# Feed-forward token-shift difference moved into the `tm` buffer with reordered mixing and gating waits, plus a half-slot shift of the attention output matmul and its evacuation

A Trainium2 kernel in raw Bass, reviewed for correctness before it was run.

## The reference

~~~python
import numpy as np
import jax
import jax.numpy as jnp
def _softmax(x, axis=-1):
    return jax.nn.softmax(x, axis=axis)
def _gelu(x):
    return jax.nn.gelu(x, approximate=True)
def _silu(x):
    return jax.nn.silu(x)
def _sigmoid(x):
    return jax.nn.sigmoid(x)
def _layernorm(x, axis=-1, eps=1e-05):
    m = jnp.mean(x, axis=axis, keepdims=True)
    v = jnp.var(x, axis=axis, keepdims=True)
    return (x - m) / jnp.sqrt(v + eps)
def _scatter_add(tgt, idx, src, axis=0):
    return tgt.at[idx].add(src)
def _segment_sum(src, seg, n):
    return jax.ops.segment_sum(src, seg, n)
kernel_name = 'mk_hybrid_d1_jaxref_r4_33d7ad'
def setup_inputs(seed: int=0):
    np.random.seed(seed)
    _w = jnp.asarray
    def _L0_attn_a_setup():
        import jax, jax.numpy as jnp
        import numpy as np
        H = 16
        def _pairwise_l2(pos):
            sq = jnp.sum((pos[:, :, None, :] - pos[:, None, :, :]) ** 2, axis=-1)
            safe = jnp.where(sq > 0, sq, 1.0)
            return jnp.where(sq > 0, jnp.sqrt(safe), 0.0)
        key = jax.random.key(seed)
        ks = jax.random.split(key, 12)
        B, S, D = (2, 512, 256)
        init = lambda k, shape: jax.random.normal(k, shape, dtype=jnp.float32) * 0.02
        return {'x': jax.random.normal(ks[0], (B, S, D), dtype=jnp.float32), 'wq': init(ks[1], (D, D)), 'bq': init(ks[2], (D,)), 'wk': init(ks[3], (D, D)), 'bk': init(ks[4], (D,)), 'wv': init(ks[5], (D, D)), 'bv': init(ks[6], (D,)), 'wo': init(ks[7], (D, D)), 'bo': init(ks[8], (D,)), 'w3d': init(ks[9], (3, D)), 'b3d': init(ks[10], (3,))}
    _L0_attn_a_in = _L0_attn_a_setup()
    def _L0_attn_b_setup():
        import jax, jax.numpy as jnp
        import numpy as np
        import math
        EMBED_DIM = 256
        N_HEADS = 16
        HEAD_DIM = EMBED_DIM // N_HEADS
        B, N = (2, 512)
        key = jax.random.key(seed)
        k1, k2, k3 = jax.random.split(key, 3)
        x = jax.random.normal(k1, (B, N, EMBED_DIM), dtype=jnp.float32)
        bound = 1.0 / math.sqrt(EMBED_DIM)
        Wkqv = jax.random.uniform(k2, (N_HEADS, EMBED_DIM, 3 * HEAD_DIM), dtype=jnp.float32, minval=-bound, maxval=bound)
        bkqv = jax.random.uniform(k3, (N_HEADS, 3 * HEAD_DIM), dtype=jnp.float32, minval=-bound, maxval=bound)
        return {'x': x, 'Wkqv': Wkqv, 'bkqv': bkqv}
    _L0_attn_b_in = _L0_attn_b_setup()
    def _L0_ffn_setup():
        import jax, jax.numpy as jnp
        import numpy as np
        DIM = 256
        def _reference_tuple_inner(x, W_r, W_k, W_v, mu_r, mu_k):
            B, T, C = x.shape
            x_prev = jnp.concatenate([jnp.zeros((B, 1, C), x.dtype), x[:, :-1, :]], axis=1)
            xr = mu_r * x + (1.0 - mu_r) * x_prev
            xk = mu_k * x + (1.0 - mu_k) * x_prev
            r = jax.nn.sigmoid(jnp.einsum('btc,dc->btd', xr, W_r))
            k = jnp.einsum('btc,dc->btd', xk, W_k)
            k_act = jnp.square(jax.nn.relu(k))
            out = r * jnp.einsum('btc,dc->btd', k_act, W_v)
            new_state = x[:, -1, :]
            return (out, new_state)
        key = jax.random.key(seed)
        ks = jax.random.split(key, 6)
        B, T, C = (8, 512, DIM)
        x = jax.random.normal(ks[0], (B, T, C), dtype=jnp.float32)
        s = 1.0 / np.sqrt(C)
        W_r = jax.random.uniform(ks[1], (C, C), jnp.float32, -s, s)
        W_k = jax.random.uniform(ks[2], (C, C), jnp.float32, -s, s)
        W_v = jax.random.uniform(ks[3], (C, C), jnp.float32, -s, s)
        mu_r = jax.random.uniform(ks[4], (C,), jnp.float32)
        mu_k = jax.random.uniform(ks[5], (C,), jnp.float32)
        return {'x': x, 'W_r': W_r, 'W_k': W_k, 'W_v': W_v, 'mu_r': mu_r, 'mu_k': mu_k}
    _L0_ffn_in = _L0_ffn_setup()
    _d = {'L0_attn_a_x': _L0_attn_a_in['x'], 'L0_attn_a_wq': _L0_attn_a_in['wq'], 'L0_attn_a_bq': _L0_attn_a_in['bq'], 'L0_attn_a_wk': _L0_attn_a_in['wk'], 'L0_attn_a_bk': _L0_attn_a_in['bk'], 'L0_attn_a_wv': _L0_attn_a_in['wv'], 'L0_attn_a_bv': _L0_attn_a_in['bv'], 'L0_attn_a_wo': _L0_attn_a_in['wo'], 'L0_attn_a_bo': _L0_attn_a_in['bo'], 'L0_attn_a_w3d': _L0_attn_a_in['w3d'], 'L0_attn_a_b3d': _L0_attn_a_in['b3d'], 'L0_attn_b_Wkqv': _L0_attn_b_in['Wkqv'], 'L0_attn_b_bkqv': _L0_attn_b_in['bkqv'], 'L0_ffn_W_r': _L0_ffn_in['W_r'], 'L0_ffn_W_k': _L0_ffn_in['W_k'], 'L0_ffn_W_v': _L0_ffn_in['W_v'], 'L0_ffn_mu_r': _L0_ffn_in['mu_r'], 'L0_ffn_mu_k': _L0_ffn_in['mu_k']}
    _x0 = _d['L0_attn_a_x']
    _d['L0_attn_a_x'] = jax.random.normal(jax.random.fold_in(jax.random.key(seed), 1), (8, 1024, 256), dtype=_x0.dtype)
    del _x0
    return _d
def reference(L0_attn_a_x, L0_attn_a_wq, L0_attn_a_bq, L0_attn_a_wk, L0_attn_a_bk, L0_attn_a_wv, L0_attn_a_bv, L0_attn_a_wo, L0_attn_a_bo, L0_attn_a_w3d, L0_attn_a_b3d, L0_attn_b_Wkqv, L0_attn_b_bkqv, L0_ffn_W_r, L0_ffn_W_k, L0_ffn_W_v, L0_ffn_mu_r, L0_ffn_mu_k):
    def _L0_attn_a_ref(x, wq, bq, wk, bk, wv, bv, wo, bo, w3d, b3d):
        import jax, jax.numpy as jnp
        import numpy as np
        H = 16
        def _pairwise_l2(pos):
            sq = jnp.sum((pos[:, :, None, :] - pos[:, None, :, :]) ** 2, axis=-1)
            safe = jnp.where(sq > 0, sq, 1.0)
            return jnp.where(sq > 0, jnp.sqrt(safe), 0.0)
        B, S, D = x.shape
        hd = D // H
        scale = 1.0 / hd ** 0.5
        V = (x @ wv.T + bv).reshape(B, S, H, hd).transpose(0, 2, 1, 3)
        pos = x @ w3d.T + b3d
        dist = _pairwise_l2(pos)
        scores = -dist[:, None, :, :] * scale
        causal = jnp.triu(jnp.ones((S, S), dtype=bool), k=1)
        scores = jnp.where(causal[None, None], -jnp.inf, scores)
        attn = jax.nn.softmax(scores, axis=-1)
        attn = jnp.nan_to_num(attn, nan=0.0)
        out = jnp.einsum('bhqk,bhkd->bhqd', attn, V)
        out = out.transpose(0, 2, 1, 3).reshape(B, S, D)
        return out @ wo.T + bo
    def _L0_attn_b_ref(x, Wkqv, bkqv):
        import jax, jax.numpy as jnp
        import numpy as np
        import math
        EMBED_DIM = 256
        N_HEADS = 16
        HEAD_DIM = EMBED_DIM // N_HEADS
        B, N = (2, 512)
        Bx, Nx, D = x.shape
        hd = Wkqv.shape[-1] // 3
        proj = jnp.einsum('bnd,hdf->bhnf', x, Wkqv) + bkqv[None, :, None, :]
        k, q, v = jnp.split(proj, 3, axis=-1)
        scores = jnp.einsum('bhqd,bhkd->bhqk', q, k) / math.sqrt(hd)
        causal = jnp.tril(jnp.ones((Nx, Nx), dtype=bool))
        scores = jnp.where(causal[None, None, :, :], scores, -jnp.inf)
        attn = jax.nn.softmax(scores, axis=-1)
        out = jnp.einsum('bhqk,bhkd->bhqd', attn, v)
        return out.transpose(0, 2, 1, 3).reshape(Bx, Nx, D)
    def _L0_ffn_ref(x, W_r, W_k, W_v, mu_r, mu_k):
        import jax, jax.numpy as jnp
        import numpy as np
        DIM = 256
        def _reference_tuple_inner(x, W_r, W_k, W_v, mu_r, mu_k):
            B, T, C = x.shape
            x_prev = jnp.concatenate([jnp.zeros((B, 1, C), x.dtype), x[:, :-1, :]], axis=1)
            xr = mu_r * x + (1.0 - mu_r) * x_prev
            xk = mu_k * x + (1.0 - mu_k) * x_prev
            r = jax.nn.sigmoid(jnp.einsum('btc,dc->btd', xr, W_r))
            k = jnp.einsum('btc,dc->btd', xk, W_k)
            k_act = jnp.square(jax.nn.relu(k))
            out = r * jnp.einsum('btc,dc->btd', k_act, W_v)
            new_state = x[:, -1, :]
            return (out, new_state)
        return _reference_tuple_inner(x, W_r, W_k, W_v, mu_r, mu_k)[0]
    x = L0_attn_a_x
    x = x + _L0_attn_a_ref(_layernorm(x, axis=-1), L0_attn_a_wq, L0_attn_a_bq, L0_attn_a_wk, L0_attn_a_bk, L0_attn_a_wv, L0_attn_a_bv, L0_attn_a_wo, L0_attn_a_bo, L0_attn_a_w3d, L0_attn_a_b3d)
    x = x + _L0_ffn_ref(_layernorm(x, axis=-1), L0_ffn_W_r, L0_ffn_W_k, L0_ffn_W_v, L0_ffn_mu_r, L0_ffn_mu_k)
    x = x + _L0_attn_b_ref(_layernorm(x, axis=-1), L0_attn_b_Wkqv, L0_attn_b_bkqv)
    x = x + _L0_ffn_ref(_layernorm(x, axis=-1), L0_ffn_W_r, L0_ffn_W_k, L0_ffn_W_v, L0_ffn_mu_r, L0_ffn_mu_k)
    return x
_drawn_inputs = setup_inputs
def setup_inputs(seed=0):
    import zlib
    import numpy as np
    out = dict(_drawn_inputs(seed))
    spreads = {}
    factors = {'L0_attn_a_wv': 5.183,
     'L0_attn_a_bv': 7.687,
     'L0_attn_a_wo': 4.174,
     'L0_attn_a_w3d': 8.0,
     'L0_attn_a_b3d': 64.0,
     'L0_ffn_mu_r': 3.232,
     'L0_attn_a_bo': 2.727}
    for name, (base, spread) in spreads.items():
        noise = np.random.default_rng([zlib.crc32(name.encode()), seed]).standard_normal(out[name].shape)
        drawn = base * np.exp(spread * noise) if base else spread * noise
        out[name] = jnp.asarray(drawn.astype(out[name].dtype))
    for name, factor in factors.items():
        out[name] = (out[name] * factor).astype(out[name].dtype)
    return out
~~~

## The kernel before

This version passed the check below.

Parts that the change does not touch are left out, as marked.

~~~python
from contextlib import ExitStack
import concourse.bass as bass
from concourse import mybir
F32 = mybir.dt.float32
BF16 = mybir.dt.bfloat16
ALU = mybir.AluOpType
ACT = mybir.ActivationFunctionType
AX = mybir.AxisListType
P = 128
B, S, C = 8, 1024, 256
H, HD = 16, 16
NT = S // P
NC = C // P
HALF = S // 2
TPH = HALF // P
GH = 4
NG = H // GH
H8 = P // HD
NHT = H // H8
EPS = 1e-5
SCALE = HD ** -0.5
TINY = 1e-30
LOWEST = -3.0e38
VC = C + 4
POS, ONE = C, C + 3
VW = HD + 1
HI, MID, LO = 0, 1, 2
K_SLOTS = (HI, MID, LO, HI, MID, HI)
Q_SLOTS = (HI, HI, HI, MID, MID, LO)
KROWS = HD * len(K_SLOTS)
SROWS = KROWS + 2
EXP_BANKS = 3
STACKS = 3
STACK_OF = (0, 1, 2, 0)
STACK_LOADS = (2, 1, 1)
STACK_NTH = (0, 0, 0, 1)
N_STACK_DMA = 9
KEY_PIECES = [(kt, P * kt, HALF) for kt in range(TPH)] + \
             [(kt, max(HALF, P * kt), S) for kt in range(NT)]
DIAGONAL = [q0 == P * kt for kt, q0, _ in KEY_PIECES]
NTH_DIAGONAL = [sum(DIAGONAL[:m]) for m in range(len(KEY_PIECES))]
QUERY_PIECES = [(i, 0, P * (i + 1)) for i in range(TPH)] + \
               [(i, 0, HALF) for i in range(TPH, NT)] + \
               [(i, HALF, P * (i + 1)) for i in range(TPH, NT)]
NP = len(KEY_PIECES)
assert NP == len(QUERY_PIECES) == 12
LEAD = NP + 2
SLOTS = NG * NP + LEAD + 3
DENSE = 2 * LEAD
BACK = 2 * (LEAD + (NG - 1) * NP + 6) + 1
P1_AT = [sum(S - P * j for j in range(kt)) for kt in range(NT)]
P1_COLS = sum(S - P * j for j in range(NT))
def bass_hybrid(nc, x, wq, bq, wk, bk, wv, bv, wo, bo, w3d, b3d, wkqv, bkqv, w_r, w_k, w_v,
                mu_r, mu_k, out):
    parts_dram = nc.dram_tensor("parts_dram", [B, 2, NHT, 3, HD, H8, S], BF16, kind="Internal").ap()
    nc.disable_value_cache = True
    with ExitStack() as ctx:
        def sb(name, shape, dt=F32):
            return ctx.enter_context(nc.sbuf_tensor(name, shape, dt))
        def psum(name):
            return ctx.enter_context(nc.psum_tensor(name, [P, HALF], F32))
        def sem(name):
            return ctx.enter_context(nc.semaphore(name))
        side = [psum(f"side{k}") for k in range(2)]
        max_bank = [psum(f"max_bank{k}") for k in range(2)]
        exp_bank = [psum(f"exp_bank{k}") for k in range(EXP_BANKS)]
        o_bank = psum("o_bank")
        ident = sb("ident", [P, P])
        identb = sb("identb", [P, P], BF16)
        mask = sb("mask", [P, HALF])
        wvp = sb("wvp", [P, NC, C + 3])
        bias_vp = sb("bias_vp", [P, C + 3])
        wrT = sb("wrT", [P, NC, C])
        wkT = sb("wkT", [P, NC, C])
        wvT = sb("wvT", [P, NC, C])
        wkq = sb("wkq", [P, NC, 2, NHT, HD, H8])
        wv3 = sb("wv3", [P, NC, H, HD])
        bv3 = sb("bv3", [P, H, HD])
        cols = sb("cols", [P, 10])
        BV, MUR, MUK, BKQ = 0, 2, 4, 6
        xa = sb("xa", [P, NT, C])
        xb = sb("xb", [P, NT, C])
        xha = sb("xha", [P, TPH, C])
        xhb = sb("xhb", [P, TPH, C])
        xta = sb("xta", [P, NC, S])
        xtb = sb("xtb", [P, NC, 1 + S])
        st = sb("st", [P, TPH, 6])
        mv = sb("mv", [P, TPH, 2])
        var_eps = sb("var_eps", [P, TPH])
        rstd = sb("rstd", [P, TPH])
        minus_half = sb("minus_half", [P, TPH])
        vp = sb("vp", [P, NT, VC])
        neg_pos = sb("neg_pos", [P, NT, 3])
        pb = sb("pb", [P, 3, S])
        sq = sb("sq", [P, 2, 3, HALF])
        p1 = sb("p1", [P, P1_COLS])
        rinv1 = sb("rinv1", [P, NT])
        xr, xk, ka = (pb[:, k, :].rearrange("p (c n) -> p c n", c=NC) for k in range(3))
        kr = sq[:, 0, 0:2, :]
        th = sq[:, 1, 0:2, :].rearrange("p a (b c) -> p (a b) c", c=C)
        tm = sb("tm", [P, TPH, C])
        x32 = sb("x32", [P, 2, HALF])
        parts = sb("parts", [P, 2, 3, HALF], BF16)
        v3 = sb("v3", [P, NT, H, VW])
        ks = [sb(f"ks{r}", [SROWS, GH, S], BF16) for r in range(STACKS)]
        qs = [sb(f"qs{r}", [SROWS, GH, S], BF16) for r in range(STACKS)]
        piece_max = sb("piece_max", [P, GH, NP])
        neg_max = sb("neg_max", [P, 2, GH, NT], BF16)
        neg_maxT = sb("neg_maxT", [GH * NT, 2, P], BF16)
        pt = sb("pt", [P, 2, GH, HALF])
        ot = sb("ot", [P, 2, HALF])
        rsum = sb("rsum", [P, TPH, GH])
        on = sb("on", [P, TPH, GH, HD])
        raw = pt[:, :, :, :].rearrange("p a b n -> p (a b n)")[:, 0:5 * NC * C].rearrange(
            "p (w a n) -> p w a n", w=5, a=NC)
        raw3d = ot[0:3, 0, 0:C]
        raw_kqv = p1[:, 0:NC * H * 48].rearrange("p (a h f) -> p a h f", a=NC, h=H)
# ... lines 118 to 120 left out
        bkq_row = rows[:, 3 * C + H * 48:3 * C + H * 48 + 2 * C].rearrange(
            "p (q t d h) -> p q t d h", q=2, t=NHT, d=HD)
        bo_all = tm[:, 0, :]
        bv_wide = tm[:, 1, :].rearrange("p (a n) -> p a n", a=NC)
        raw_loaded, rows_loaded, cleared, consts_ready, rows_ready, bv_spread, weights_ready = (
            sem(n) for n in ("raw_loaded", "rows_loaded", "cleared", "consts_ready", "rows_ready",
# ... lines 127 to 131 left out
        STAGES = ("att1", "ffn2", "proj3", "ffn4")
# ... lines 133 to 135 left out
        tr_full = {s: sem(f"{s}_tr_full") for s in STAGES}
        xt_ready = {s: sem(f"{s}_xt_ready") for s in STAGES}
        v1_full, vp_ready, neg_ready, pb_full, pb_ready = (
            sem(n) for n in ("v1_full", "vp_ready", "neg_ready", "pb_full", "pb_ready"))
# ... lines 140 to 142 left out
        FF = ("ffn2", "ffn4")
# ... lines 144 to 164 left out
        def summed_after(p):
            return [t for t in range(NT) if (t if t < TPH else TPH + t) == p - 2]
        def normaliser(s, src, dst, n, ready):
            dve = nc.vector
            def statistics(h):
# ... lines 170 to 188 left out
            return statistics, apply
        def dve_normalise(s, src, dst, n, ready):
            statistics, apply = normaliser(s, src, dst, n, ready)
            statistics(0)
# ... lines 193 to 199 left out
            yield
        def dve_att1(n):
            dve = nc.vector
            def loaded(h):
# ... lines 204 to 213 left out
            def distance(p):
# ... lines 215 to 218 left out
                dve.scalar_tensor_tensor(out=sq[:, p % 2, 0, 0:w], in0=sq[:, p % 2, 0, 0:w],
                                         scalar=TINY, in1=sq[:, p % 2, 2, 0:w],
                                         op0=ALU.max, op1=ALU.add).then_inc(dist2_ready, 1)
            def residual(t):
                dve.wait_ge(pv1_full, 8 * n + t + 1)
                dve.reciprocal(rinv1[:, t:t + 1], side[t % 2][:, ONE:ONE + 1]).then_inc(rinv_done, 1)
                dve.wait_ge(rinv_done, 8 * n + t + 1)
                dve.scalar_tensor_tensor(out=xa[:, t, :], in0=side[t % 2][:, 0:C],
                                         scalar=rinv1[:, t:t + 1], in1=xa[:, t, :],
                                         op0=ALU.mult, op1=ALU.add).then_inc(x1_done, 1)
            yield from dve_normalise("att1", xa, xha, n, loaded)
            yield
            values(0)
# ... lines 232 to 240 left out
            values(6)
            values(7)
            negate(1)
            yield
            yield
            yield
            yield
            for p in range(NP + 2):
                yield
                for t in summed_after(p):
                    residual(t)
                yield
                if p < NP:
                    distance(p)
                yield
        def dve_ffn(s, src, n, previous, half=None):
            dve = nc.vector
            def ready(h):
                if s == "ffn2":
                    dve.wait_ge(x1_done, 8 * n + TPH * (h + 1))
                else:
                    dve.wait_ge(xb_added, 8 * n + 2 * (NG - 1) + h + 1)
            def mix(h):
                dve.wait_ge(diff_done[s], 2 * n + h + 1)
                if h == 1:
                    dve.wait_ge(r_full[s], 4 * n + 2)
                before = xtb[:, :, HALF * h:HALF * h + HALF]
                for dst, mu, done in ((xr, MUR, xr_ready), (xk, MUK, xk_ready)):
                    for c in range(NC):
                        last = dve.scalar_tensor_tensor(
                            out=dst[:, c, :], in0=xk[:, c, :], scalar=cols[:, mu + c:mu + c + 1],
                            in1=before[:, c, :], op0=ALU.mult, op1=ALU.add)
                    last.then_inc(done[s], 1)
            def gate(h, j):
                if j == 0 and h == 0:
                    dve.wait_ge(*previous)
                elif j == 0:
                    dve.wait_ge(x_added[s], 2 * n + 1)
                dve.wait_ge(th_ready[s], 4 * n + 2 * h + j + 1)
                dve.wait_ge(v_full[s], 4 * n + 2 * h + j + 1)
                dve.tensor_tensor(tm[:, 2 * j:2 * j + 2, :], th[:, 2 * j:2 * j + 2, :],
                                  side[j][:, :].rearrange("p (t c) -> p t c", c=C),
                                  ALU.mult).then_inc(tm_ready[s], 1)
            if half is not None:
                statistics, apply = normaliser(s, src, xhb, n, ready)
                statistics(half)
                yield
                apply(half)
                yield
                yield
                mix(half)
                yield
                for _ in range(4):
                    yield
                gate(half, 0)
                yield
                gate(half, 1)
                yield
                yield
                return
            yield from dve_normalise(s, src, xhb, n, ready)
            mix(0)
            yield
            for _ in range(4):
                yield
            gate(0, 0)
            yield
            gate(0, 1)
            mix(1)
            yield
            for _ in range(4):
                yield
            gate(1, 0)
            yield
            gate(1, 1)
            yield
        def dve_proj3(n):
            dve = nc.vector
            def ready(h):
                dve.wait_ge(x_added["ffn2"], 2 * n + h + 1)
            def split(j):
                r = j % 2
                if j >= 2:
                    dve.wait_ge(part_stored[r], 64 * n + 16 * (j // 2))
                else:
                    dve.wait_ge(part_stored[r], 64 * n)
                dve.wait_ge(x32_ready, 8 * n + j + 1)
                dve.tensor_copy(parts[:, r, HI, :], x32[:, r, :]).then_inc(hi_done, 1)
                dve.wait_ge(hi_done, 8 * n + j + 1)
                dve.tensor_tensor(x32[:, r, :], x32[:, r, :], parts[:, r, HI, :],
                                  ALU.subtract).then_inc(rest_done, 1)
                dve.wait_ge(rest_done, 8 * n + j + 1)
                dve.tensor_copy(parts[:, r, MID, :], x32[:, r, :]).then_inc(mid_done, 1)
            yield from dve_normalise("proj3", xa, xha, n, ready)
            yield
            yield
# ... lines 337 to 340 left out
        def dve_values3(n):
# ... lines 342 to 349 left out
            yield
        def act_transposed(s, dst, off, n, h):
            for c in range(NC):
                nc.scalar.wait_ge(tr_full[s], 4 * n + 2 * h + c + 1)
                nc.scalar.activation(dst[:, c, off + HALF * h:off + HALF * (h + 1)], side[c][:, :],
                                     ACT.Copy).then_inc(xt_ready[s], 1)
        def act_att1(n):
            act = nc.scalar
# ... lines 358 to 362 left out
            def square(p, c):
# ... lines 364 to 367 left out
                if c == 0:
                    act.wait_ge(neg_ready, 2 * n + kt // TPH + 1)
                    act.wait_ge(pb_ready, 6 * n + (3 if q1 <= HALF else 6))
                    act.wait_ge(p1_exp, NP * n + max(0, p - 1))
                mm = act.activation(sq[:, p % 2, c, 0:w], pb[:, c, q0:q1], ACT.Square,
                                    bias=neg_pos[:, kt, c:c + 1])
# ... lines 374 to 377 left out
            def transform(p, k):
# ... lines 379 to 390 left out
                else:
                    if p == 0:
                        act.wait_ge(pv1_full, 8 * n)
                    act.wait_ge(dist_done, NP * n + p + 1)
                    act.activation(p1[:, at:at + w], d, ACT.Exp, scale=-SCALE).then_inc(p1_exp, 1)
            yield
            yield
# ... lines 398 to 414 left out
            for p in range(NP + 2):
# ... lines 416 to 423 left out
                yield
        def act_ffn(s, n, half=None):
            act = nc.scalar
            def relu_k(h, j):
                act.wait_ge(k_full[s], 4 * n + 2 * h + j + 1)
                if h == 1:
                    act.wait_ge(ka_ready[s], 4 * n + j + 1)
                act.activation(kr[:, j, :], side[j][:, :], ACT.Relu).then_inc(kr_ready[s], 1)
            def sigmoid(h, j, k):
                job = 4 * n + 2 * h + j + 1
                r = th[:, 2 * j:2 * j + 2, :]
                if k == 0:
                    if h == 1:
                        act.wait_ge(tm_ready[s], 4 * n + j + 1)
                    act.wait_ge(r_full[s], job)
                    act.activation(r, side[j][:, :].rearrange("p (t c) -> p t c", c=C),
                                   ACT.Exp, scale=-1.0).then_inc(rexp_done[s], 1)
# ... lines 441 to 470 left out
        def act_proj3(n):
# ... lines 472 to 479 left out
            for j in range(8):
                kq, ht = (j // NHT) % 2, j % NHT
                act.wait_ge(kq_full, 8 * n + j + 1)
                if j >= 2:
                    act.wait_ge(lo_done, 8 * n + j - 1)
                else:
                    act.wait_ge(lo_done, 8 * n)
                act.activation(x32[:, j % 2, :], side[j % 2][:, :], ACT.Identity,
                               bias=cols[:, BKQ + 2 * kq + ht:BKQ + 2 * kq + ht + 1]).then_inc(x32_ready, 1)
                yield
            yield
# ... lines 491 to 495 left out
        def pool_att1(n):
            pool = nc.gpsimd
            def select(p):
                kt, q0, _ = KEY_PIECES[p]
                if not DIAGONAL[p]:
                    return
                block = p1[:, P1_AT[kt]:P1_AT[kt] + P]
                pool.wait_ge(p1_exp, NP * n + p + 1).then_inc(p1_seen, 1)
# ... lines 504 to 509 left out
                yield
            for p in range(NP + 2):
                if p >= 2:
                    select(p - 2)
                yield
                if p < NP:
                    w = KEY_PIECES[p][2] - KEY_PIECES[p][1]
                    pool.wait_ge(sq_ready, NP * n + p + 1)
                    pool.tensor_tensor(sq[:, p % 2, 0, 0:w], sq[:, p % 2, 0, 0:w],
                                       sq[:, p % 2, 1, 0:w], ALU.add).then_inc(sum_ready, 1)
                yield
                yield
        def pool_ffn(s, src, n, half=None):
            pool = nc.gpsimd
            def difference(h):
                pool.wait_ge(xt_ready[s], 4 * n + 2 * h + 2)
                if h == 1:
                    pool.wait_ge(k_full[s], 4 * n + 2)
                lo = HALF * h
                pool.tensor_tensor(xk[:, :, :], xtb[:, :, 1 + lo:1 + lo + HALF], xtb[:, :, lo:lo + HALF],
                                   ALU.subtract).then_inc(diff_done[s], 1)
            def square_k(h, j):
                pool.wait_ge(kr_ready[s], 4 * n + 2 * h + j + 1)
                pool.tensor_tensor(ka[:, j, :], kr[:, j, :], kr[:, j, :],
                                   ALU.mult).then_inc(ka_ready[s], 1)
            def add(h):
                pool.wait_ge(tm_ready[s], 4 * n + 2 * h + 2)
                x_half = src[:, TPH * h:TPH * (h + 1), :]
                pool.tensor_tensor(x_half, x_half, tm[:, :, :], ALU.add).then_inc(x_added[s], 1)
            if half is not None:
                pool_rstd(s, n, half)
                yield
                yield
                difference(half)
                yield
                yield
                yield
                square_k(half, 0)
                yield
                square_k(half, 1)
                yield
                yield
                yield
                yield
                add(half)
                yield
                return
            pool_rstd(s, n, 0)
            yield
# ... lines 559 to 583 left out
        def pool_proj3(n):
# ... lines 585 to 592 left out
            for j in range(8):
                nc.gpsimd.wait_ge(mid_done, 8 * n + j + 1)
                nc.gpsimd.tensor_tensor(parts[:, j % 2, LO, :], x32[:, j % 2, :], parts[:, j % 2, MID, :],
                                        ALU.subtract).then_inc(lo_done, 1)
                yield
            yield
# ... lines 599 to 623 left out
        def sp_copy(n, h):
            nc.sync.wait_ge(x_added["ffn2"], 2 * n + h + 1)
            if not (isinstance(n, int) and n == 0):
                nc.sync.wait_ge(out_stored[h], 16 * n)
            nc.sync.dma_start(xb[:, TPH * h:TPH * (h + 1), :], xa[:, TPH * h:TPH * (h + 1), :]
                              ).then_inc(xb_copied[h], 16)
        def sp_store(n, h):
            nc.sync.wait_ge(x_added["ffn4"], 2 * n + h + 1)
            nc.sync.dma_start(out_tok[n][:, TPH * h:TPH * (h + 1), :], xb[:, TPH * h:TPH * (h + 1), :]
                              ).then_inc(out_stored[h], 16)
        def sp_stack(n, g):
# ... lines 635 to 638 left out
            elif not (isinstance(n, int) and n == 0):
                nc.sync.wait_ge(s_full, GH * NP * (NG * (n - 1) + (NG if g == 0 else g + 1)))
            for k in range(2):
                nc.sync.wait_ge(part_stored[k], 64 * n + 64)
# ... lines 643 to 654 left out
        def side_job(k, taken, value):
# ... lines 656 to 658 left out
            return side[k]
        def pe_transposed(s, src, n, h):
            nc.tensor.wait_ge(xh_ready[s], 2 * n + h + 1)
            for c in range(NC):
# ... lines 663 to 667 left out
        def pe_att1(n):
            pe = nc.tensor
            def values(t):
                if t % TPH == 0:
                    pe.wait_ge(xt_ready["att1"], 4 * n + 2 * (t // TPH) + 2)
                bank = side_job(t % 2, vp_ready, 8 * n + t + 1)
                for c in range(NC):
# ... lines 675 to 710 left out
            for p in range(NP + 2):
# ... lines 712 to 715 left out
                yield
        def pe_ffn(s, n, half=None):
            pe = nc.tensor
            def keys(h, j):
                pe.wait_ge(xk_ready[s], 2 * n + h + 1)
                bank = side_job(j, kr_ready[s], 4 * n + 2 * h + j + 1)
                for c in range(NC):
                    mm = pe.matmul(bank[:, :], wkT[:, c, P * j:P * (j + 1)], xk[:, c, :],
                                   start=(c == 0), stop=(c == NC - 1))
                mm.then_inc(k_full[s], 1)
            def pair(h, j, lhs, rhs, full, taken):
                bank = side_job(j, taken, 4 * n + 2 * h + j + 1)
# ... lines 728 to 733 left out
            def receptance(h, j):
                pe.wait_ge(xr_ready[s], 2 * n + h + 1)
                pair(h, j, xr, wrT, r_full[s], rexp_done[s])
            def values(h, j):
# ... lines 738 to 754 left out
        def pe_proj3(n):
# ... lines 756 to 763 left out
            for j in range(8):
                h, kq, ht = j // 4, (j // NHT) % 2, j % NHT
                pe.wait_ge(xt_ready["proj3"], 4 * n + 2 * h + 2)
                bank = side_job(j % 2, x32_ready, 8 * n + j + 1)
                for c in range(NC):
                    mm = pe.matmul(bank[:, :], wkq[:, c, kq, ht, :, :], xta[:, c, HALF * h:HALF * (h + 1)],
                                   start=(c == 0), stop=(c == NC - 1))
                mm.then_inc(kq_full, 1)
# ... lines 772 to 774 left out
        def pe_values3(n):
            for j in range(4):
                bank = side_job(j % 2, v3_ready, 4 * n + j + 1)
                for t in range(2):
                    at = P * (2 * j + t)
                    for c in range(NC):
                        mm = nc.tensor.matmul(bank[:, C * t:C * (t + 1)], xta[:, c, at:at + P],
                                              wv3[:, c, :, :], start=(c == 0), stop=(c == NC - 1))
                mm.then_inc(v3_full, 1)
            yield
        def negmax_group(t, s):
            g, late = divmod(t - NP, NP)
            return g if s == 1 and late == 0 and 0 <= g < NG else None
        def output_group(t, s, h):
            g, late = divmod(t - LEAD - (NP + 2 if h else TPH + 2), NP)
            return g if s == 0 and late == 0 and 0 <= g < NG else None
        def pe_att3(i, t, s):
            pe = nc.tensor
            heads = range(2 * s, 2 * s + 2)
            e = t - LEAD
            if t < NG * NP and s == 0 and t % NP == 0:
                g = t // NP
                r = STACK_OF[g]
                pe.wait_ge(stack_ready[r], 16 * N_STACK_DMA * (STACK_LOADS[r] * i + STACK_NTH[g] + 1))
            if 0 <= e < NG * NP and s == 0 and e % NP == 0:
                pe.wait_ge(crow_ready, 32 * (NG * i + e // NP + 1))
            for j in heads:
                if t < NG * NP:
                    g, m = divmod(t, NP)
                    tile, k0, k1 = QUERY_PIECES[m]
                    r = STACK_OF[g]
                    k = GH * t + j
                    pe.wait_ge(max_free, GH * NG * NP * i + max(0, k - 1))
                    pe.matmul(max_bank[k % 2][:, 0:k1 - k0], qs[r][0:KROWS, j, P * tile:P * (tile + 1)],
                              ks[r][0:KROWS, j, k0:k1], start=True, stop=True).then_inc(max_full, 1)
                if 0 <= e < NG * NP:
                    g, m = divmod(e, NP)
                    kt, q0, q1 = KEY_PIECES[m]
                    r = STACK_OF[g]
                    k = GH * e + j
                    pe.wait_ge(exp_done, GH * NG * NP * i + max(0, k + 1 - EXP_BANKS))
                    pe.matmul(exp_bank[k % EXP_BANKS][:, 0:q1 - q0], ks[r][:, j, P * kt:P * (kt + 1)],
                              qs[r][:, j, q0:q1], start=True, stop=True).then_inc(s_full, 1)
            if s == 0 and 1 <= e <= NG * NP:
                g, m = divmod(e - 1, NP)
                kt, q0, q1 = KEY_PIECES[m]
                h = 0 if m < TPH else 1
                pe.wait_ge(exp_done, GH * (NG * NP * i + e))
                if DIAGONAL[m]:
                    pe.wait_ge(sel_done, NG * NT * i + NT * g + NTH_DIAGONAL[m] + 1)
                if kt == 0:
                    pe.wait_ge(ot_ready, 8 * i + 2 * g + h)
                for j in range(GH):
                    mm = pe.matmul(o_bank[32 * j:32 * j + VW, q0 - HALF * h:q1 - HALF * h],
                                   v3[:, kt, GH * g + j, :], pt[:, (e - 1) % 2, j, 0:q1 - q0],
                                   start=(kt == 0), stop=(q1 - q0 == P), skip_group_check=True)
                mm.then_inc(pv_done, 1)
        def pe_rows3(i, t, s):
            pe = nc.tensor
            g = negmax_group(t, s)
            if g is not None:
                pe.wait_ge(negmax_ready, NG * i + g + 1)
                bank = side_job(g % 2, negmaxT_ready, NG * i + g + 1)[:, :].bitcast(BF16)
# ... lines 838 to 841 left out
            for h in range(2):
                g = output_group(t, s, h)
                if g is not None:
                    pe.wait_ge(ot_ready, 8 * i + 2 * g + h + 1)
                    bank = side_job(h, on_ready, 8 * i + 2 * g + h + 1)
                    for q in range(TPH):
                        mm = pe.transpose(bank[:, P * q:P * (q + 1)], ot[:, h, P * q:P * (q + 1)], ident[:, :])
                    mm.then_inc(on_full, 1)
        def act_att3(i, t, s):
            act = nc.scalar
            e = t - LEAD
            if 0 <= e < NG * NP:
                m = e % NP
                kt, q0, q1 = KEY_PIECES[m]
                if s == 0:
                    act.wait_ge(pv_done, NG * NP * i + max(0, e - 1))
                for j in range(2 * s, 2 * s + 2):
                    k = GH * e + j
                    act.wait_ge(s_full, GH * NG * NP * i + k + 1)
                    act.activation(pt[:, e % 2, j, 0:q1 - q0], exp_bank[k % EXP_BANKS][:, 0:q1 - q0], ACT.Exp,
                                   scale=SCALE).then_inc(exp_done, 1)
            if s == 0:
                return
            for h, at in ((0, TPH), (1, NP)):
                if e >= at and (e - at) % NP == 0 and (e - at) // NP < NG:
                    g = (e - at) // NP
                    act.wait_ge(pv_done, NG * NP * i + NP * g + (TPH if h == 0 else NP))
                    act.wait_ge(on_full, 8 * i + max(0, 2 * g + h - 1))
                    act.activation(ot[:, h, :], o_bank[:, :], ACT.Copy).then_inc(ot_ready, 1)
        def dve_att3(i, t, s):
            dve = nc.vector
            if t < NG * NP:
                g, m = divmod(t, NP)
                tile, k0, k1 = QUERY_PIECES[m]
                w = k1 - k0
                if m == 0 and s == 0:
                    dve.wait_ge(negmax_ready, NG * i + g)
                for j in range(2 * s, 2 * s + 2):
                    k = GH * t + j
                    dve.wait_ge(max_full, GH * NG * NP * i + k + 1).then_inc(scores_seen, 1)
                    if k1 == P * (tile + 1):
                        dve.tensor_tensor_reduce(max_bank[k % 2][:, 0:w], max_bank[k % 2][:, 0:w],
                                                 mask[:, HALF - w:HALF], 1.0, LOWEST, ALU.add, ALU.max,
                                                 piece_max[:, j, m:m + 1]).then_inc(max_free, 1)
                    else:
                        dve.tensor_reduce(piece_max[:, j, m:m + 1], max_bank[k % 2][:, 0:w], AX.X,
                                          ALU.max).then_inc(max_free, 1)
                if m == NP - 1 and s == 1:
                    base = 2 * (NG * i + g)
                    dve.wait_ge(max_free, GH * (NG * NP * i + t + 1))
                    dve.tensor_tensor(piece_max[:, :, TPH:NT], piece_max[:, :, TPH:NT],
                                      piece_max[:, :, NT:NP], ALU.max).then_inc(c_step, 1)
                    dve.wait_ge(c_step, base + 1)
                    dve.tensor_scalar(neg_max[:, 0, :, :], piece_max[:, :, 0:NT], -1.0, None,
                                      ALU.mult).then_inc(c_step, 1)
                    dve.wait_ge(c_step, base + 2)
                    dve.scalar_tensor_tensor(out=neg_max[:, 1, :, :], in0=piece_max[:, :, 0:NT],
                                             scalar=-1.0, in1=neg_max[:, 0, :, :], op0=ALU.mult,
                                             op1=ALU.subtract).then_inc(negmax_ready, 1)
        def dve_rows3(i, t, s):
            dve = nc.vector
            g = negmax_group(t, s)
            if g is not None:
                dve.wait_ge(negmaxT_full, NG * i + g + 1)
                dve.wait_ge(crow_ready, 32 * (NG * i + g))
# ... lines 907 to 910 left out
            for h in range(2):
                g = output_group(t, s, h)
                if g is not None:
                    n = 8 * i + 2 * g + h
                    dve.wait_ge(on_full, n + 1)
# ... lines 916 to 923 left out
        def pool_att3(i, t, s):
            pool = nc.gpsimd
            e = t - LEAD
            if s == 1 and 0 <= e < NG * NP and DIAGONAL[e % NP]:
                block = pt[:, e % 2, :, 0:P]
                pool.wait_ge(exp_done, GH * (NG * NP * i + e + 1)).then_inc(exp_seen, 1)
# ... lines 930 to 941 left out
        def sp_rows3(i, t, s):
# ... lines 943 to 949 left out
            if t == LEAD + NP and s == 0:
                sp_stack(i, 3)
        def chain(*stages):
            for stage in stages:
                yield from stage
# ... lines 955 to 978 left out
        N_BEFORE = N_ATT1 + N_FFN + N_PROJ3
        N_LAST = 2
        def schedule(eng, att, rows, before, first, ffn4, last, enter=None):
            def attend(i, chunks, front):
                attend_with(att, rows, i, chunks, front, N_HALF_FFN, enter is not None)
# ... lines 984 to 998 left out
        def nothing(n):
            yield
        def idle(n):
            for _ in range(N_LAST):
                yield
        def no_ffn(n, half=None):
            for _ in range(N_FFN if half is None else N_HALF_FFN):
                yield
# ... lines 1007 to 1045 left out
        def _(pool):
# ... lines 1047 to 1056 left out
            pool.memset(minus_half[:, :], -0.5).then_inc(consts_ready, 1)
            pool.memset(xtb[:, :, 0:1], 0.0).then_inc(consts_ready, 1)
            pool.memset(vp[:, :, ONE:ONE + 1], 1.0).then_inc(consts_ready, 1)
            pool.memset(v3[:, :, :, HD:VW], 1.0).then_inc(consts_ready, 1)
            pool.wait_ge(consts_ready, 7)
            for r in range(STACKS):
                pool.memset(ks[r][KROWS:SROWS, :, :], 1.0).then_inc(consts_ready, 1)
            def before(n):
                return chain(pool_att1(n), pool_ffn("ffn2", xa, n), pool_proj3(n))
# ... lines 1066 to 1077 left out
        def _(dve):
# ... lines 1079 to 1092 left out
            job = 0
            for dst in (wvp, wrT, wkT, wvT):
                for a in range(NC):
                    dve.wait_ge(setup_full, job + 1)
                    dve.tensor_copy(dst[:, a, 0:C], side[job % 2][:, 0:C]).then_inc(setup_taken, 1)
                    job += 1
            dve.wait_ge(setup_full, job + 1)
            dve.tensor_copy(cols[:, :], side[job % 2][:, 0:10]).then_inc(setup_taken, 1)
            job += 1
            dve.memset(bv_wide, 1.0).then_inc(bv_spread, 1)
            dve.wait_ge(setup_taken, job)
            dve.wait_ge(bv_spread, 1)
            for a in range(NC):
                dve.tensor_scalar(bv_wide[:, a, :], bv_wide[:, a, :], cols[:, BV + a:BV + a + 1], None,
                                  ALU.mult).then_inc(bv_spread, 1)
            dve.wait_ge(setup_full, job + 1)
            dve.tensor_copy(wvp[:, :, C:C + 3],
                            side[job % 2][:, 0:3 * NC].rearrange("p (a k) -> p a k", a=NC)
                            ).then_inc(setup_taken, 1)
            job += 1
            dve.wait_ge(setup_full, job + 1)
            dve.tensor_tensor(bias_vp[:, 0:C], side[job % 2][:, 0:C], bo_all, ALU.add).then_inc(setup_taken, 1)
            job += 1
            dve.wait_ge(setup_full, job + 2)
            for a in range(NC):
                dve.tensor_copy(wvp[:, a, 0:C], side[job % 2][:, 0:C]).then_inc(setup_taken, 1)
                job += 1
            dve.memset(rinv1[:, :], 0.0).then_inc(weights_ready, 1)
            dve.wait_ge(weights_ready, 1)
            dve.wait_ge(consts_ready, 7 + STACKS)
            def before_ffn2(n):
                if isinstance(n, int) and n < 2:
                    return x_added["ffn2"], 2 * n
                return x_added["ffn4"], 2 * (n - 1)
            def before_ffn4(n):
                if isinstance(n, int) and n == B - 1:
                    return x_added["ffn4"], 2 * n
                return x_added["ffn2"], 2 * (n + 2)
            def before(n):
                return chain(dve_att1(n), dve_ffn("ffn2", xa, n, before_ffn2(n)), dve_proj3(n))
            schedule(dve, dve_att3, dve_rows3, before, dve_values3,
                     lambda n, h: dve_ffn("ffn4", xb, n, before_ffn4(n), h), idle)
        @block.tensor
        def _(pe):
            pe.wait_ge(consts_ready, 7 + STACKS)
            pe.wait_ge(raw_loaded, 16 * 8)
            pe.wait_ge(rows_loaded, 16 * 7)
            pe.wait_ge(rows_ready, 2)
            jobs = [0]
            def setup_job():
                jobs[0] += 1
                return side_job((jobs[0] - 1) % 2, setup_taken, jobs[0])
            for k in (1, 2, 3, 4):
                for c in range(NC):
                    bank = setup_job()
                    for a in range(NC):
                        mm = pe.transpose(bank[:, P * a:P * (a + 1)], raw[:, k, a, P * c:P * (c + 1)], ident[:, :])
# ... lines 1150 to 1178 left out
_INS = ['L0_attn_a_x', 'L0_attn_a_wq', 'L0_attn_a_bq', 'L0_attn_a_wk', 'L0_attn_a_bk', 'L0_attn_a_wv',
# ... lines 1180 to 1182 left out
_OUTS = [((B, S, C), 'float32')]
def kernel(**inputs):
# ... lines 1185 to 1190 left out
    for name in _INS:
        a = _np.ascontiguousarray(inputs[name])
        arrays[f"in_{name}_dram"] = a
        args.append(nc.dram_tensor(f"in_{name}_dram", a.shape, _mybir.dt.from_np(a.dtype), kind="ExternalInput").ap())
    for i, (shape, dtype) in enumerate(_OUTS):
        dt = _mybir.dt.from_np(_np.dtype(dtype))
        args.append(nc.dram_tensor(f"out_{i}_dram", shape, dt, kind="ExternalOutput").ap())
# ... lines 1198 to 1201 left out
~~~

## The change

The token-shift difference gets its own storage as a view of `tm`, so GPSIMD no longer has to wait until the key matmuls release `xk`. It is produced one channel chunk at a time, and `xk` is mixed before `xr`, so the key matmuls can start earlier. The second half of the unsplit feed-forward is mixed before the first half's gate, and the gate's waits on earlier additions give way to a wait on the mixing itself. In the last attention, the value matmul moves to the second half of a slot and the copy of its accumulator to the first half of the next, which gives the exponentials and selections more slack.

~~~diff
--- before.py
+++ after.py
@@ -28,9 +28,9 @@
 K_SLOTS = (HI, MID, LO, HI, MID, HI)
 Q_SLOTS = (HI, HI, HI, MID, MID, LO)
 KROWS = HD * len(K_SLOTS)
 SROWS = KROWS + 2
-EXP_BANKS = 3
+MAX_BANKS, EXP_BANKS = 2, 3
 STACKS = 3
 STACK_OF = (0, 1, 2, 0)
 STACK_LOADS = (2, 1, 1)
 STACK_NTH = (0, 0, 0, 1)
@@ -61,9 +61,9 @@
             return ctx.enter_context(nc.psum_tensor(name, [P, HALF], F32))
         def sem(name):
             return ctx.enter_context(nc.semaphore(name))
         side = [psum(f"side{k}") for k in range(2)]
-        max_bank = [psum(f"max_bank{k}") for k in range(2)]
+        max_bank = [psum(f"max_bank{k}") for k in range(MAX_BANKS)]
         exp_bank = [psum(f"exp_bank{k}") for k in range(EXP_BANKS)]
         o_bank = psum("o_bank")
         ident = sb("ident", [P, P])
         identb = sb("identb", [P, P], BF16)
@@ -98,8 +98,9 @@
         xr, xk, ka = (pb[:, k, :].rearrange("p (c n) -> p c n", c=NC) for k in range(3))
         kr = sq[:, 0, 0:2, :]
         th = sq[:, 1, 0:2, :].rearrange("p a (b c) -> p (a b) c", c=C)
         tm = sb("tm", [P, TPH, C])
+        diff = tm[:, :, :].rearrange("p a b -> p (a b)").rearrange("p (c n) -> p c n", c=NC)
         x32 = sb("x32", [P, 2, HALF])
         parts = sb("parts", [P, 2, 3, HALF], BF16)
         v3 = sb("v3", [P, NT, H, VW])
         ks = [sb(f"ks{r}", [SROWS, GH, S], BF16) for r in range(STACKS)]
@@ -252,31 +253,31 @@
                 yield
                 if p < NP:
                     distance(p)
                 yield
-        def dve_ffn(s, src, n, previous, half=None):
+        def dve_ffn(s, src, n, half=None):
             dve = nc.vector
             def ready(h):
                 if s == "ffn2":
                     dve.wait_ge(x1_done, 8 * n + TPH * (h + 1))
                 else:
                     dve.wait_ge(xb_added, 8 * n + 2 * (NG - 1) + h + 1)
             def mix(h):
-                dve.wait_ge(diff_done[s], 2 * n + h + 1)
-                if h == 1:
-                    dve.wait_ge(r_full[s], 4 * n + 2)
                 before = xtb[:, :, HALF * h:HALF * h + HALF]
-                for dst, mu, done in ((xr, MUR, xr_ready), (xk, MUK, xk_ready)):
+                for dst, mu, done in ((xk, MUK, xk_ready), (xr, MUR, xr_ready)):
+                    if h == 1:
+                        dve.wait_ge((k_full if dst is xk else r_full)[s], 4 * n + 2)
                     for c in range(NC):
+                        if dst is xk:
+                            dve.wait_ge(diff_done[s], 4 * n + 2 * h + c + 1)
                         last = dve.scalar_tensor_tensor(
-                            out=dst[:, c, :], in0=xk[:, c, :], scalar=cols[:, mu + c:mu + c + 1],
+                            out=dst[:, c, :], in0=diff[:, c, :], scalar=cols[:, mu + c:mu + c + 1],
                             in1=before[:, c, :], op0=ALU.mult, op1=ALU.add)
                     last.then_inc(done[s], 1)
             def gate(h, j):
-                if j == 0 and h == 0:
-                    dve.wait_ge(*previous)
-                elif j == 0:
-                    dve.wait_ge(x_added[s], 2 * n + 1)
+                if j == 0:
+                    mixed = h + 1 if half is not None or h == 1 else 2
+                    dve.wait_ge(xr_ready[s], 2 * n + mixed)
                 dve.wait_ge(th_ready[s], 4 * n + 2 * h + j + 1)
                 dve.wait_ge(v_full[s], 4 * n + 2 * h + j + 1)
                 dve.tensor_tensor(tm[:, 2 * j:2 * j + 2, :], th[:, 2 * j:2 * j + 2, :],
                                   side[j][:, :].rearrange("p (t c) -> p t c", c=C),
@@ -302,12 +303,12 @@
             mix(0)
             yield
             for _ in range(4):
                 yield
+            mix(1)
             gate(0, 0)
             yield
             gate(0, 1)
-            mix(1)
             yield
             for _ in range(4):
                 yield
             gate(1, 0)
@@ -521,14 +522,13 @@
                 yield
         def pool_ffn(s, src, n, half=None):
             pool = nc.gpsimd
             def difference(h):
-                pool.wait_ge(xt_ready[s], 4 * n + 2 * h + 2)
-                if h == 1:
-                    pool.wait_ge(k_full[s], 4 * n + 2)
-                lo = HALF * h
-                pool.tensor_tensor(xk[:, :, :], xtb[:, :, 1 + lo:1 + lo + HALF], xtb[:, :, lo:lo + HALF],
-                                   ALU.subtract).then_inc(diff_done[s], 1)
+                for c in range(NC):
+                    pool.wait_ge(xt_ready[s], 4 * n + 2 * h + c + 1)
+                    pool.tensor_tensor(diff[:, c, :], xtb[:, c, 1 + HALF * h:1 + HALF * (h + 1)],
+                                       xtb[:, c, HALF * h:HALF * (h + 1)],
+                                       ALU.subtract).then_inc(diff_done[s], 1)
             def square_k(h, j):
                 pool.wait_ge(kr_ready[s], 4 * n + 2 * h + j + 1)
                 pool.tensor_tensor(ka[:, j, :], kr[:, j, :], kr[:, j, :],
                                    ALU.mult).then_inc(ka_ready[s], 1)
@@ -803,10 +803,10 @@
                     g, m = divmod(t, NP)
                     tile, k0, k1 = QUERY_PIECES[m]
                     r = STACK_OF[g]
                     k = GH * t + j
-                    pe.wait_ge(max_free, GH * NG * NP * i + max(0, k - 1))
-                    pe.matmul(max_bank[k % 2][:, 0:k1 - k0], qs[r][0:KROWS, j, P * tile:P * (tile + 1)],
+                    pe.wait_ge(max_free, GH * NG * NP * i + max(0, k + 1 - MAX_BANKS))
+                    pe.matmul(max_bank[k % MAX_BANKS][:, 0:k1 - k0], qs[r][0:KROWS, j, P * tile:P * (tile + 1)],
                               ks[r][0:KROWS, j, k0:k1], start=True, stop=True).then_inc(max_full, 1)
                 if 0 <= e < NG * NP:
                     g, m = divmod(e, NP)
                     kt, q0, q1 = KEY_PIECES[m]
@@ -814,9 +814,9 @@
                     k = GH * e + j
                     pe.wait_ge(exp_done, GH * NG * NP * i + max(0, k + 1 - EXP_BANKS))
                     pe.matmul(exp_bank[k % EXP_BANKS][:, 0:q1 - q0], ks[r][:, j, P * kt:P * (kt + 1)],
                               qs[r][:, j, q0:q1], start=True, stop=True).then_inc(s_full, 1)
-            if s == 0 and 1 <= e <= NG * NP:
+            if s == 1 and 1 <= e <= NG * NP:
                 g, m = divmod(e - 1, NP)
                 kt, q0, q1 = KEY_PIECES[m]
                 h = 0 if m < TPH else 1
                 pe.wait_ge(exp_done, GH * (NG * NP * i + e))
@@ -859,11 +859,11 @@
                     k = GH * e + j
                     act.wait_ge(s_full, GH * NG * NP * i + k + 1)
                     act.activation(pt[:, e % 2, j, 0:q1 - q0], exp_bank[k % EXP_BANKS][:, 0:q1 - q0], ACT.Exp,
                                    scale=SCALE).then_inc(exp_done, 1)
-            if s == 0:
+            if s == 1:
                 return
-            for h, at in ((0, TPH), (1, NP)):
+            for h, at in ((0, TPH + 1), (1, NP + 1)):
                 if e >= at and (e - at) % NP == 0 and (e - at) // NP < NG:
                     g = (e - at) // NP
                     act.wait_ge(pv_done, NG * NP * i + NP * g + (TPH if h == 0 else NP))
                     act.wait_ge(on_full, 8 * i + max(0, 2 * g + h - 1))
@@ -879,13 +879,13 @@
                 for j in range(2 * s, 2 * s + 2):
                     k = GH * t + j
                     dve.wait_ge(max_full, GH * NG * NP * i + k + 1).then_inc(scores_seen, 1)
                     if k1 == P * (tile + 1):
-                        dve.tensor_tensor_reduce(max_bank[k % 2][:, 0:w], max_bank[k % 2][:, 0:w],
+                        dve.tensor_tensor_reduce(max_bank[k % MAX_BANKS][:, 0:w], max_bank[k % MAX_BANKS][:, 0:w],
                                                  mask[:, HALF - w:HALF], 1.0, LOWEST, ALU.add, ALU.max,
                                                  piece_max[:, j, m:m + 1]).then_inc(max_free, 1)
                     else:
-                        dve.tensor_reduce(piece_max[:, j, m:m + 1], max_bank[k % 2][:, 0:w], AX.X,
+                        dve.tensor_reduce(piece_max[:, j, m:m + 1], max_bank[k % MAX_BANKS][:, 0:w], AX.X,
                                           ALU.max).then_inc(max_free, 1)
                 if m == NP - 1 and s == 1:
                     base = 2 * (NG * i + g)
                     dve.wait_ge(max_free, GH * (NG * NP * i + t + 1))
@@ -1119,20 +1119,12 @@
                 job += 1
             dve.memset(rinv1[:, :], 0.0).then_inc(weights_ready, 1)
             dve.wait_ge(weights_ready, 1)
             dve.wait_ge(consts_ready, 7 + STACKS)
-            def before_ffn2(n):
-                if isinstance(n, int) and n < 2:
-                    return x_added["ffn2"], 2 * n
-                return x_added["ffn4"], 2 * (n - 1)
-            def before_ffn4(n):
-                if isinstance(n, int) and n == B - 1:
-                    return x_added["ffn4"], 2 * n
-                return x_added["ffn2"], 2 * (n + 2)
             def before(n):
-                return chain(dve_att1(n), dve_ffn("ffn2", xa, n, before_ffn2(n)), dve_proj3(n))
+                return chain(dve_att1(n), dve_ffn("ffn2", xa, n), dve_proj3(n))
             schedule(dve, dve_att3, dve_rows3, before, dve_values3,
-                     lambda n, h: dve_ffn("ffn4", xb, n, before_ffn4(n), h), idle)
+                     lambda n, h: dve_ffn("ffn4", xb, n, h), idle)
         @block.tensor
         def _(pe):
             pe.wait_ge(consts_ready, 7 + STACKS)
             pe.wait_ge(raw_loaded, 16 * 8)
~~~

## The check

The check is the build for the chip, then a run in the instruction-level simulator with its race detector on. The run must end, and the outputs must be finite and agree with the reference within bounds. The ways it can end:

A. it passes
B. a data race: two accesses to the same memory (SBUF, PSUM or DRAM) that nothing orders, a PSUM bank conflict among them
C. a semaphore race: a wait that different increments can meet, or an increment or clear that is not ordered with a wait and can change what the wait sees
D. deadlock or hang: instructions wait on each other for ever, whether the build finds the cycle, the simulator stops, or the run times out
E. NaN or inf turns up in an output or on the way
F. wrong values: finite, but they differ from the reference by more than the check allows
G. a read of memory that was never written or still holds another tile's data, or an access out of bounds
H. the build refuses the kernel: no space, an operand or instruction that the hardware rules do not allow, or a check of the builder such as low-precision accumulation
I. the chip stops the program with an error

## The review, before the run

**`tm` and `diff`.** `diff` is the whole of `tm` (4·256 = 2·512 words). In the feed-forward stages the buffer now has two writers, Pool `difference` and DVE `gate`, and two readers, DVE `mix` and Pool `add`. The pairs are taken in turn.

- `difference(h)` to `mix(h)`: `diff_done` rises twice per half, and the wait `4 * n + 2 * h + c + 1` matches. Safe.
- `mix` to `gate`: `gate(0, 0)` of the unsplit stage waits for `xr_ready` at `2n + 2`, which is after both mixes. In the split stage `half + 1` suffices. Safe.
- `gate` to `add`: `tm_ready` is unchanged. Safe.
- `add(0)` to `gate(1, 0)`: the `x_added` wait is gone. The remaining path is Pool order to `square_k(1, *)`, then `ka_ready`, the PE values and `v_full`. It holds if `add(0)` precedes `square_k(1, 0)` on Pool. The slot pattern of the half version suggests this.
- `add` to the next stage's `difference(0)`, and ffn4 half 0 to half 1: `pool_rstd` follows `add` on Pool and feeds DVE, PE, ACT and `xt_ready`. Safe.
- `mix(0)` to `difference(1)` in the unsplit ffn2: this is the doubtful pair.

**The doubtful pair, for n = 0.** `difference(1)` overwrites both chunks of `diff` and waits only for `xt_ready` at 3 and 4. Those come from the half-1 transposes, which follow `apply(1)`. `dve_normalise` finishes before `mix(0)` starts, so `xt_ready` says nothing about `mix(0)`.

Pool order supplies one more link: `square_k(0, *)` waits on `kr_ready`, which follows `k_full`, and `keys` waits on `xk_ready` ≥ 1. The loop is now `((xk, MUK, xk_ready), (xr, MUR, xr_ready))`. `xk_ready` therefore rises after the two `xk` operations, while two more reads of `diff` for `xr` are still to come.

Before the change, `xr` was mixed first and `difference(1)` waited for `k_full`, so that chain covered every read. Now only `xr_ready` covers the last two reads. It leads to `receptance`, `r_full` and the sigmoid, none of which Pool waits on before `difference(1)`. `difference(1)` cannot sit behind `add(0)`, because `add(0)` needs `gate(0, 1)`, which is behind `mix(1)`.

The slots (mix, then squares two and three slots later) put keys ahead of receptance and both relus ahead of the sigmoid, so ACT order adds no path. In later batches, interleaved attention waits may order the pair by accident. The first `before(0)` should have none. The values would probably be right on real timing, but nothing orders the accesses.

**`xk` and `xr`.** `mix(1)` waits for `k_full` and `r_full` at `4n + 2` before overwriting what PE reads. Safe.

**Deadlock.** `mix(1)` before `gate(0, 0)` needs `receptance(0, 1)` and `difference(1)`. Neither needs a gate, provided Pool issues `difference(1)` before `add(0)`. The old mixing slot supports that.

**Attention shift.**
- PV of tile e−1 at `s == 1` waits for 4e exponentials. The score matmul before it needs at most 4e+1, whose exponential needs `pv_done` ≥ e−1, issued one slot earlier. No cycle.
- The `o_bank` copy at e = 5 (or 13) in half 0 waits for 4 (or 12) PVs, the last of them issued at e = 4 (or 12), `s == 1`. The next `kt == 0` matmul at `s == 1` waits for `ot_ready`. No bank conflict.
- The last copy is at t = 63 and its transposes at t = 64, inside the 65 slots.
- `pt` has two slots, guarded by `pv_done` ≥ e−1. Safe.

**Other points.** `MAX_BANKS` equals the old constant, so `k + 1 - 2` is the old wait. The mixing formula, dtypes and `xtb` columns are unchanged, and half 1 reads column 512 only after half 0 wrote it. No uninitialised read found.

The least trusted place is `difference(1)` against the `xr` loop of `mix(0)`.

A 0.20, B 0.65, C 0.02, D 0.07, E 0.01, F 0.03, G 0.01, H 0.01, I 0.00

Forecast: B

## The result

The version failed with a data race.

~~~text
RaceCondition: Single-core race (core 0)
WRITE(tm) without proper synchronization with prior op READ(tm) which is DVE instruction #122, but this WRITE is only synchronized with DVE instructions through #121.
Prior Instruction I-7065 : DVE TensorScalarPtr out=[dt.float32@pb_set:[[3072, 128], [1, 512]]] in=[dt.float32@tm_set:[[1024, 128], [1, 512]], dt.float32@cols_set+2:[[10, 128], [1, 1]], dt.float32@xtb_set:[[2050, 128], [1, 512]]] op0=AluOpType.mult reverse0=False op1=AluOpType.add reverse1=False apply_transpose=False is_tensor_scalar_addr=False is_scalar_tensor_tensor=True is_tensor_tensor_scan=False negate_second_output=False 
Current Instruction I-989 :  PL TensorTensor wait:S[ffn2_xt_ready]>=3 out=[dt.float32@tm_set:[[1024, 128], [1, 512]]] in=[dt.float32@xtb_set+513:[[2050, 128], [1, 512]], dt.float32@xtb_set+512:[[2050, 128], [1, 512]]] op=AluOpType.subtract  update:S[ffn2_diff_done]++1
~~~

## The repair

A later version passed the same check. Against the failing version:

~~~diff
--- before.py
+++ after.py
@@ -269,20 +269,21 @@
                     for c in range(NC):
                         if dst is xk:
                             dve.wait_ge(diff_done[s], 4 * n + 2 * h + c + 1)
                         last = dve.scalar_tensor_tensor(
                             out=dst[:, c, :], in0=diff[:, c, :], scalar=cols[:, mu + c:mu + c + 1],
                             in1=before[:, c, :], op0=ALU.mult, op1=ALU.add)
                     last.then_inc(done[s], 1)
             def gate(h, j):
                 if j == 0:
-                    mixed = h + 1 if half is not None or h == 1 else 2
-                    dve.wait_ge(xr_ready[s], 2 * n + mixed)
+                    dve.wait_ge(xr_ready[s], 2 * n + (h + 1 if half is not None else 2))
+                    if h == 1:
+                        dve.wait_ge(x_added[s], 2 * n + 1)
                 dve.wait_ge(th_ready[s], 4 * n + 2 * h + j + 1)
                 dve.wait_ge(v_full[s], 4 * n + 2 * h + j + 1)
                 dve.tensor_tensor(tm[:, 2 * j:2 * j + 2, :], th[:, 2 * j:2 * j + 2, :],
                                   side[j][:, :].rearrange("p (t c) -> p t c", c=C),
                                   ALU.mult).then_inc(tm_ready[s], 1)
             if half is not None:
                 statistics, apply = normaliser(s, src, xhb, n, ready)
                 statistics(half)
                 yield
@@ -517,18 +518,22 @@
                     w = KEY_PIECES[p][2] - KEY_PIECES[p][1]
                     pool.wait_ge(sq_ready, NP * n + p + 1)
                     pool.tensor_tensor(sq[:, p % 2, 0, 0:w], sq[:, p % 2, 0, 0:w],
                                        sq[:, p % 2, 1, 0:w], ALU.add).then_inc(sum_ready, 1)
                 yield
                 yield
         def pool_ffn(s, src, n, half=None):
             pool = nc.gpsimd
             def difference(h):
+                if h == 1:
+                    pool.wait_ge(xr_ready[s], 2 * n + 1)
+                    if half is not None:
+                        pool.wait_ge(x_added[s], 2 * n + 1)
                 for c in range(NC):
                     pool.wait_ge(xt_ready[s], 4 * n + 2 * h + c + 1)
                     pool.tensor_tensor(diff[:, c, :], xtb[:, c, 1 + HALF * h:1 + HALF * (h + 1)],
                                        xtb[:, c, HALF * h:HALF * (h + 1)],
                                        ALU.subtract).then_inc(diff_done[s], 1)
             def square_k(h, j):
                 pool.wait_ge(kr_ready[s], 4 * n + 2 * h + j + 1)
                 pool.tensor_tensor(ka[:, j, :], kr[:, j, :], kr[:, j, :],
                                    ALU.mult).then_inc(ka_ready[s], 1)
~~~

## Which parts matter

Each of these was run through the same check:

- only the part of the repair at lines 278 to 279 (from `mixed = h + 1 if half is not None or h == 1 else 2`) of the failing version: failed with a data race, as before
- only the part of the repair at lines 526 to 526 (from `for c in range(NC):`) of the failing version: passed the check

## Why

**The fault.** The unsplit `ffn2` stage keeps the token-shift difference in one buffer, `diff`, a view of all of `tm`. `difference(0)` fills it, `mix(0)` on DVE reads it four times, and `difference(1)` on Pool fills it again. Nothing in the printed code orders the last two of those four reads before the second fill; the message reports the first of the two.

The message names both ends. The write is `PL TensorTensor` with `wait:S[ffn2_xt_ready]>=3` and inputs `xtb_set+513` and `xtb_set+512`. In `pool.wait_ge(xt_ready[s], 4 * n + 2 * h + c + 1)` that is n = 0, h = 1, c = 0, so it is the first write of `difference(1)` in the first batch.

The read writes `pb_set` at offset 0, takes `cols_set+2` as scalar and `xtb_set` at offset 0. `xr` is `pb[:, 0, :]` and `MUR` is 2, so it is the `xr` operation of `mix(0)` for c = 0.

**Why the order ends one instruction short.** The wait on `xt_ready` does not help. The half-1 transposes depend on the normalisation, not on `mix(0)`.

The loop is now `((xk, MUK, xk_ready), (xr, MUR, xr_ready))`, so `xk_ready` rises after the second `xk` operation. On Pool, `square_k(0, j)` waits on `kr_ready`, which follows `k_full`, which follows `xk_ready`. If the squares precede `difference(1)`, Pool is ordered after the `xk` operations and no further.

That fits "only synchronized with DVE instructions through #121" with the read at #122: for h = 0 the first `xr` operation directly follows the second `xk` one. Pool's unsplit body is left out, so this path is an inference from the message and the half version.

**Why the version before was ordered.** It mixed `xr` first and `xk` last, and `difference(1)` waited for `k_full`. That chain began at the last reader. The change swapped the mixing order and removed that wait. Keeping the `k_full` wait alone would not have covered the `xr` reads, because of the two mixing semaphores `keys` waits for `xk_ready` and not for `xr_ready` (not run).

**The repair.** The part in `difference` decides: alone it passed the check. For `ffn2`, `half` is `None`, so the only line of that part which acts there is `pool.wait_ge(xr_ready[s], 2 * n + 1)`.

`xr_ready` rises once per mix, on the last `xr` operation, so each batch adds 2. The value 2n + 1 means that `mix(0)` of batch n has finished all four reads. It did not deadlock in the passing runs: the wait in `mix(0)` is on `diff_done`, raised by `difference(0)`, which is earlier on Pool. This cures the fault, because the write now waits for the last read.

The part in `gate` does not touch the pair. Alone it failed with a data race, as before. Its added `x_added` wait orders `add(0)` before `gate(1, 0)`, and the passing run without it shows that the check finds that pair already ordered. The rewritten `mixed` expression gives the same values as before.

**What is not settled.** The `x_added` wait in `difference`, taken only when `half is not None`, was not run apart from the `xr_ready` wait. The code suggests it is not needed for this race: `ffn4` half 1 follows `add(0)` on Pool, and `add(0)` waits on `tm_ready`, which follows `mix(0)` on DVE. The attention shift and `MAX_BANKS` are in the passing version unchanged.

## On a chip

The hazard is real on a chip as well: the Trainium skill's page "Trainium Architecture — The Big Picture" says the engines run in parallel and are synchronised only by semaphores, and calls unsynchronised access to the same memory a real hazard. If Pool got ahead, half 0 of `xr` would be mixed from half 1's difference and give a wrong receptance. If Pool's order is as inferred above, Pool would first have to wait for the key matmuls and the relus and do the squares while DVE has only two operations left, so the reads may usually win; no run shows how often.

## The review in hindsight

The review was right, and it named both the letter and the pair. The step that decided it was asking which semaphore covers the last reader: "`xk_ready` therefore rises after the two `xk` operations, while two more reads of `diff` for `xr` are still to come." The message stops one DVE instruction short of the first of those two reads, in the first batch, as the review placed it.

It also compared with the old order, where "that chain covered every read", and so showed which property the swap removed.

Its reading of Pool's unsplit order was taken from the half version because those lines are left out. The message fits that reading. Its conditional closing of `add(0)` to `gate(1, 0)` was borne out for the check: the `difference` part passed without the added `gate` wait. Its remark that "The values would probably be right on real timing" was not tested by any run.

## What to carry to other kernels

When a buffer that is refilled has several readers, find the last read on each engine that reads it, and check that the refill is ordered after the completion of each of them. Swapping two consumers, or moving data into a shared buffer, can leave a wait chain that begins at the consumer that is no longer last. A wait that shows the refill's own inputs are ready does not by itself show that the old contents have been read. Adding a wait elsewhere on the same buffer may not help: here the `gate` part alone still raced, while the wait at the refill passed.
